# A change to a kernel

A Trainium2 kernel in Tile. Each change is traced through the code before it is run; then its result is given, and at the end why.

## The inputs

The reference program's inputs, by name, type and shape:

~~~text
x: float32 [4, 64, 64, 128]
L0_conv_in_proj_w: float32 [512, 128]
L0_conv_conv_w: float32 [256, 1, 3, 3]
L0_conv_conv_b: float32 [256]
L0_conv_x_proj_weight: float32 [4, 40, 256]
L0_conv_dt_projs_weight: float32 [4, 256, 8]
L0_conv_dt_projs_bias: float32 [4, 256]
L0_conv_A_logs: float32 [1024, 16]
L0_conv_Ds: float32 [1024]
L0_conv_out_norm_w: float32 [256]
L0_conv_out_norm_b: float32 [256]
L0_conv_out_proj_w: float32 [128, 256]
L1_conv_w1: float32 [128, 128, 16, 2]
L1_conv_w2: float32 [128, 128, 16, 2]
L1_conv_ff_w0: float32 [128, 512]
L1_conv_ff_b0: float32 [512]
L1_conv_ff_w1: float32 [512, 128]
L1_conv_ff_b1: float32 [128]
L1_conv_ln_g: float32 [128]
L1_conv_ln_b: float32 [128]
L2_conv_key_w: float32 [1, 16, 16, 9, 2]
L2_conv_key_skip_w: float32 [1, 16]
L2_conv_key_skip_b: float32 [16]
L2_conv_query_w: float32 [1, 16, 16, 9, 2]
L2_conv_query_skip_w: float32 [1, 16]
L2_conv_query_skip_b: float32 [16]
L2_conv_value_w: float32 [1, 16, 16, 9, 2]
L2_conv_value_skip_w: float32 [1, 16]
L2_conv_value_skip_b: float32 [16]
L2_conv_proj_w: float32 [16, 1, 32, 17, 2]
L2_conv_proj_skip_w: float32 [16, 1]
L2_conv_proj_skip_b: float32 [1]
L2_conv_norm1_g: float32 [1]
L2_conv_norm1_b: float32 [1]
L2_conv_attn_norm_g: float32 [1]
L2_conv_attn_norm_b: float32 [1]
L2_conv_norm2_g: float32 [1]
L2_conv_norm2_b: float32 [1]
L2_conv_mixer_w1: float32 [1, 1, 32, 17, 2]
L2_conv_mixer_skip_w1: float32 [1, 1]
L2_conv_mixer_skip_b1: float32 [1]
L2_conv_mixer_norm_g1: float32 [1]
L2_conv_mixer_norm_b1: float32 [1]
L2_conv_mixer_w2: float32 [1, 1, 32, 17, 2]
L2_conv_mixer_skip_w2: float32 [1, 1]
L2_conv_mixer_skip_b2: float32 [1]
L2_conv_mixer_norm_g2: float32 [1]
L2_conv_mixer_norm_b2: float32 [1]
L2_conv_mixer_out_g: float32 [1]
L2_conv_mixer_out_b: float32 [1]
L3_conv_qkv_w: float32 [384, 128]
L3_conv_qkv_b: float32 [384]
L3_conv_rpb: float32 [4, 13, 13]
L3_conv_proj_w: float32 [128, 128]
L3_conv_proj_b: float32 [128]
~~~

## The kernel

This version passes the check below. Parts that the changes do not touch are left out, as marked.

~~~python
import itertools
from contextlib import ExitStack
from copy import copy
import numpy as np
import concourse.bass as bass
import concourse.tile as tile
from concourse import mybir
from concourse.masks import make_identity
F32 = mybir.dt.float32
AF = mybir.ActivationFunctionType
ALU = mybir.AluOpType
AX = mybir.AxisListType
PSUM = bass.MemoryType.PSUM
P = 128
Q = 68
NB = 4
NT = 4096
DM = 128
NJ = NT // P
CH = 512
NCH = NT // CH
K4 = 4
WD = 32 * 129 * 16
NS = 16
class Shared:
# ... lines 26 to 36 left out
        self.nc.scalar.activation(r, var, AF.Sqrt, bias=self.eps5[: shape[0]])
        self.nc.vector.reciprocal(r, r)
        return r
    def group_norm(self, src, psum, small, keep=None, tag="gt"):
        nc = self.nc
        st = small.tile([P, NCH, 6], F32, name="gn_st")
        for c in range(NCH):
# ... lines 44 to 47 left out
            if keep is not None:
                nc.scalar.copy(keep[:, c * CH : (c + 1) * CH], ps)
# ... lines 50 to 67 left out
def layer0(sh, A, x_in, x_out, scr):
    tc, nc = sh.tc, sh.nc
    with ExitStack() as ctx:
        pool = lambda name, bufs, **kw: ctx.enter_context(tc.tile_pool(name=name, bufs=bufs, **kw))
        wp = pool("l0w", 1)
        tmp = pool("l0tmp", 2)
        small = pool("l0small", 2)
# ... lines 75 to 81 stand in the diff
        cols = wp.tile([P, 14], F32, name="cols")
        nc.sync.dma_start(cols, A["l0_cols"])
        conv_b = cols[:, 0:2]
        Ds = cols[:, 2:10].rearrange("p (k s) -> p k s", k=K4)
# ... lines 86 to 88 left out
        w_x = wp.tile([P, 2, K4, 48], F32, name="w_x")
        nc.sync.dma_start(w_x, A["x_proj"].rearrange("(s p) k c -> p s k c", p=P))
        w_dt = wp.tile([65, K4, 2 * P], F32, name="w_dt")
        nc.vector.memset(w_dt, 0.0)
        nc.sync.dma_start(w_dt[0:8], A["dt_proj"])
        nc.sync.dma_start(w_dt[64:65], A["dt_bias"])
        xds = [wp.tile([65, CH], F32, name=f"xd{n}") for n in range(2)]
        for xd in xds:
            nc.vector.memset(xd, 0.0)
            nc.vector.memset(xd[64:65, :], 1.0)
        def exp_rstd(pool, var, shape, tag):
            r = pool.tile(shape, F32, name=tag)
            nc.scalar.activation(r, var, AF.Ln, bias=sh.eps5[: shape[0]])
            nc.scalar.activation(r, r, AF.Exp, scale=-0.5)
# ... lines 103 to 121 left out
        for s in range(2):
            tap = taps[:, s]
            nc.vector.tensor_tensor(tap, tap, w_in[:, s : s + 1, :].to_broadcast([P, 9, P]), ALU.mult)
        tiles = lambda ap: ap.rearrange("(q p) d -> p q d", p=P)
        def before(b, bank, later):
            st = small.tile([P, NCH, 6], F32, name="gn_st")
            for c in range(NCH):
                yield "l"
                t = tmp.tile([P, 4, DM], F32, name="xs", tag="t2", bufs=4)
                nc.sync.dma_start(t, tiles(x_in(b)[c * CH : (c + 1) * CH, :]))
                yield "m"
                pt = bank("gn_ps")
                for q in range(4):
                    nc.tensor.transpose(pt[:, q * P : (q + 1) * P], t[:, q, :], sh.ident)
                later("dve", lambda c=c, pt=pt: nc.vector.bn_stats(st[:, c, :], pt))
            yield "m"
            s_, o_ = sh.group_scale(st, psm, small, "m", exp_rstd)
            for c in range(NCH):
                yield "l"
                r0, r1 = max(8 * c - 1, 0), min(8 * c + 9, 64)
                j0, j1 = r0 // 2, (r1 + 1) // 2
                t = tmp.tile([P, 6, DM], F32, name="xt", bufs=1)
                nc.sync.dma_start(t[:, 0 : j1 - j0], tiles(x_in(b)[j0 * P : j1 * P, :]))
                xn = tmp.tile([P, 10, 66], F32, name="xn")
                nc.gpsimd.memset(xn[:, :, 0:66:65], 0.0)
                if c == 0:
                    nc.gpsimd.memset(xn[:, 0, :], 0.0)
                if c == NCH - 1:
                    nc.gpsimd.memset(xn[:, 9, :], 0.0)
                for j in range(j0, j1, 3):
                    yield "m"
                    e = min(j + 3, j1)
                    pt = bank("x_ps")
                    for q in range(j, e):
                        nc.tensor.transpose(pt[:, (q - j) * P : (q - j + 1) * P], t[:, q - j0, :], sh.ident)
                    a, z = max(r0, 2 * j), min(r1, 2 * e)
                    later(
                        "dve",
# ... lines 160 to 162 left out
                        s_,
# ... lines 164 to 167 left out
                for s in range(2):
                    yield "z"
                    zp = bank("zp")
                    nc.tensor.matmul(zp, lhsT=w_in[:, 2 + s, :], rhs=xn[:, 1:9, 1:65], start=True, stop=True)
                    silu(zp, 0.0, 0.0, scr(f"z{b % 3}")[s, :, c * CH : (c + 1) * CH], later, (0, 0, 1))
                for s in range(2):
                    for t in range(9):
                        yield "c"
                        if t == 0:
                            pm = bank("cv")
# ... lines 178 to 185 left out
                    bias = conv_b[:, s : s + 1], conv_nb[:, s : s + 1]
                    xo = silu(pm, *bias, scr(f"xr{b % 2}")[s, :, c * CH : (c + 1) * CH], later, (0, 1, 2))
                    later("act0", by_columns, xo, scr(f"xw{b % 2}")[s], c, slots=4)
        def silu(v, bias, minus, dst, later, wait):
            e = tmp.tile([P, CH], F32, name="e", tag="t2", bufs=4)
            def product():
                nc.vector.scalar_tensor_tensor(e, v, bias, e, ALU.add, ALU.mult)
                nc.sync.dma_start(dst, e)
            later("act0", nc.scalar.activation, e, v, AF.Exp, scale=-1.0, bias=minus)
            later("act1", nc.scalar.activation, e, e, AF.Ln, bias=1.0, slots=1 + wait[0])
            later("act0" if wait[1] else "act2", nc.scalar.activation, e, e, AF.Exp, scale=-1.0, slots=1 + wait[1])
            later("dve", product, slots=1 + wait[2])
# ... lines 198 to 204 stand in the diff
                yield "l"
                rows = slice(c * CH, (c + 1) * CH)
                y = tmp.tile([P, 4, 2 * P], F32, name="yf", tag="t4", bufs=4)
                nc.sync.dma_start(y, tiles(scr(f"y2{b % 2}")[rows, :]))
                z = tmp.tile([P, 2, CH], F32, name="zf", tag="t4", bufs=4)
                nc.sync.dma_start(z, scr(f"z{b % 3}")[:, :, rows].rearrange("s p t -> p s t"))
# ... lines 211 to 214 left out
                later("act1", nc.scalar.activation, rs, mv[:, :, 1], AF.Ln, bias=sh.eps5)
                yield "n"
                nb = spare("nb")[:, 0:4]
                nc.scalar.activation(nb, rs, AF.Exp, scale=-0.5)
                for q in range(4):
                    later("dve", normed, y[:, q, :], mv[:, q, 0:1], nb[:, q : q + 1])
                yg = tmp.tile([P, 2, CH], F32, name="yg", bufs=2)
                for s in range(2):
                    yield "m"
                    pt = spare("pg")
                    for q in range(4):
                        nc.tensor.transpose(pt[:, q * P : (q + 1) * P], y[:, q, s * P : (s + 1) * P], sh.ident)
                    norm = dict(scale=on_w[:, s : s + 1], bias=on_b[:, s : s + 1])
                    later("act0", nc.scalar.activation, yg[:, s, :], pt, AF.Identity, **norm)
                yield "f"
                xr = tmp.tile([P, 4, DM], F32, name="xr", tag="t2", bufs=4)
                nc.sync.dma_start(xr, tiles(x_in(b)[rows, :]))
                nc.gpsimd.tensor_tensor(yg, yg, z, ALU.mult)
                yield "m"
                op = spare("op").rearrange("p (q d) -> p q d", q=4)
                for q in range(4):
                    for s in range(2):
                        nc.tensor.matmul(
                            op[:, q, :], lhsT=yg[:, s, q * P : (q + 1) * P], rhs=w_out[:, s, :], start=(s == 0), stop=(s == 1)
                        )
                later("dve", residual, b, rows, xr, op)
        def normed(y, mean, factor):
            nc.vector.scalar_tensor_tensor(y, y, mean, factor.to_broadcast([P, 2 * P]), ALU.subtract, ALU.mult)
        def residual(b, rows, xr, op):
            nc.vector.tensor_tensor(xr, xr, op, ALU.add)
            nc.sync.dma_start(tiles(x_out(b)[rows, :]), xr)
        def fetch(b, k, c):
            u = tmp.tile([P, 2, CH], F32, name="u")
            pc = NCH - 1 - c if k >= 2 else c
            nc.sync.dma_start(
                u, scr(f"xw{b % 2}" if k % 2 else f"xr{b % 2}")[:, :, pc * CH : (pc + 1) * CH].rearrange("s p t -> p s t")
# ... lines 251 to 286 stand in the diff
            return Bb
        spare = lambda name: psm.tile([P, CH], F32, name=name, tag="m")
        ring = [0]
        def any_bank(name):
            ring[0] += 1
            return spare(name) if ring[0] % 4 == 0 else psx.tile([P, CH], F32, name=name, tag="x")
        for _ in before(0, any_bank, lambda place, f, *a, slots=1, **kw: f(*a, **kw)):
            pass
# ... lines 295 to 307 stand in the diff
        def transposed():
            nonlocal copied
            todo, copied = copied, None
# ... lines 311 to 324 left out
            if todo is not None:
                products(*todo)
            if pt is not None:
                hT = tmp.tile([P, 4, 2 * P], F32, name="hT")
                copied = G, q, hT
                return lambda: nc.scalar.copy(hT, pt.rearrange("p j s d -> p j (s d)"))
            return lambda: None
        def products(G, q, hT):
            U = G["unit"]
            rev = U["rev"]
# ... lines 335 to 341 stand in the diff
                            t0 = (2 * e + r) * P
                            nc.tensor.matmul(
                                U["yT"][e][:, r, s * P : (s + 1) * P],
# ... lines 345 to 351 left out
            for j in range(4):
                jo = 3 - j if rev else j
                nc.tensor.matmul(
                    U["yT"][e][32 * jo : 32 * jo + 32, qo % 2, :],
# ... lines 356 to 362 left out
            if G["g"] == 3 and q % 2:
                y, k = U["y"], U["k"]
                ye = y[:, 2 * e : 2 * e + 2, :]
                if k == 1:
                    nc.scalar.copy(ye, U["yT"][e])
                else:
                    nc.vector.tensor_tensor(ye, ye, U["yT"][e], ALU.add)
                if k == 2:
                    for r in range(2):
                        nc.vector.bn_stats(U["st"][:, 4 * U["pc"] + 2 * e + r, 0, :], y[:, 2 * e + r, :])
                if q == 3:
                    nc.sync.dma_start(U["dst"](k), y)
# ... lines 375 to 381 stand in the diff
            todo.setdefault((slot + slots, place), []).append(lambda: f(*a, **kw))
        def flush(place, at=None):
            for f in todo.pop((slot if at is None else at, place), ()):
                f()
        def flush_all():
            for at in range(slot, slot + 6):
                for place in ("dve", "act0", "act1", "act2"):
                    flush(place, at)
        with tc.manual_schedule(engines=order):
            for i, (b, k, c) in enumerate(units):
                if i % per == 0:
                    ln_st = small.tile([P, NJ, 1, 6], F32, name="ln_st")
                    if b + 1 < NB:
                        sides.insert(0, Side(before(b + 1, spare, later), 17 + 8 * 23, NS * i, 28 * NS))
                rev = k >= 2
                pc = NCH - 1 - c if rev else c
                dst = lambda n, pc=pc, b=b: tiles(scr(f"y2{b % 2}" if n == 2 else f"y{n}")[pc * CH : (pc + 1) * CH, :])
                delta, du = ready
                if c == 0:
                    state = small.tile([P, 2, NS], F32, name="state")
# ... lines 402 to 408 stand in the diff
                    if q == 0:
                        B_now = Bb
                        if g < 3:
                            Bb = broadcast(bd, g + 1)
                        elif i + 1 < len(units):
                            Bb = broadcast(bd_next, 0)
                        h = tmp.tile([P, 2, CH, 4], F32, name="h", bufs=3)
                        G = dict(unit=unit, g=g, h=h, q=0)
# ... lines 417 to 438 stand in the diff
                        nc.sync.dma_start(W, Wd[g, 0 : P * CH].rearrange("(p t a) -> p t a", p=P, a=16))
                    if q == 3:
                        queue.append(G)
                        if c < NCH - 1:
                            nc.sync.dma_start(state[:, :, 4 * g : 4 * g + 4], h[:, :, CH - 1, :])
# ... lines 444 to 455 stand in the diff
                            src = scr("y3").rearrange("(w q r) d -> r w q d", w=64, r=2)
                            for r in range(2):
                                nc.sync.dma_start(y[64 * r : 64 * r + 64], src[r, :, 4 * c : 4 * c + 4, :])
                        elif k != 1:
                            nc.sync.dma_start(y, dst(1 if k == 3 else 0))
                    inside = [d for d in sides if d.inside]
                    free = n not in BUSY and not inside and slot >= taken
                    able = dict(f=False, l=False, m=free, n=free and n != 5, z=free and n != 5, c=free and n == 11)
                    for d in inside or [d for d in sides if able[d.need] and d.due(slot)][:1]:
                        taken = slot + dict(m=1, n=2, z=2, c=3)[d.need]
                        d.free_at = slot + 1
                        d.step()
                    for d in sides:
                        if d.need in ("f", "l") and d.due(slot):
                            if d.need == "l":
                                d.free_at = slot + 3
# ... lines 472 to 478 stand in the diff
                        for d in sides:
                            d.finish(flush_all)
                    if b + 1 < NB:
                        sides = [Side(after(b, ln_st, later, range(NCH)), 8 * 6, NS * (i + 1) + 8, (28 if b + 2 < NB else 22) * NS)]
                elif b == NB - 1 and i % per == 3 * per // 4:
                    done = [NS * (i + 1 + n) + 8 for n in range(NCH)]
                    sides.append(Side(after(b, ln_st, later, range(NCH - 1, -1, -1)), 8 * 6, done[0], 1, done))
            while queue or copied:
                transposed()()
            for d in sides:
                d.finish(flush_all)
class Side:
    def __init__(self, pieces, count, first, slots, loads=()):
        self.pieces, self.count, self.first, self.slots, self.loads = pieces, count, first, slots, list(loads)
        self.done, self.run, self.free_at = 0, 0, first
        self.need = next(pieces)
    @property
    def inside(self):
        return self.need == "c" and self.run % 9 > 0
    def due(self, slot):
        wait = self.need == "l" and self.loads and slot < self.loads[0]
        return not wait and slot >= self.free_at and self.done * self.slots <= (slot - self.first) * self.count
    def step(self):
        if self.need == "l" and self.loads:
            self.loads.pop(0)
        self.done += 1
        self.run = self.run + 1 if self.need == "c" else 0
        self.need = next(self.pieces, None)
# ... lines 507 to 511 left out
def layer1_weights(sh, A, wp):
# ... lines 513 to 525 left out
    w["rows"] = wp.tile([P, 3, P], F32, name="rows1")
    nc.scalar.dma_start(w["rows"], A["l1_rows"].partition_broadcast(P))
# ... lines 528 to 530 left out
def layer1_image(sh, w, pools, x_dram, x_out, x=None):
    nc = sh.nc
    big, tmp, small, ps = pools
    if x is None:
        x = big.tile([P, NJ, DM], F32, name="x1")
        load_image(nc, x, x_dram)
    s_, o_ = sh.group_norm(lambda j: x[:, j, :], ps, small, tag="a")
    o8 = small.tile([P, 1], F32, name="o8")
    nc.vector.tensor_scalar(o8, o_, 8.0, None, ALU.mult)
    hT = big.tile([P, NT], F32, name="hT", bufs=1)
    for axis in range(2):
        if axis == 0:
            xa = x
        else:
            xa = big.tile([P, NJ, DM], F32, name="xa", bufs=1)
# ... lines 546 to 572 stand in the diff
            for q in range(4):
                l0 = 4 * (4 * g + q)
                nc.tensor.transpose(pt[:, q, :], G[:, l0 : l0 + 4].rearrange("p l m c -> p (l m c)"), sh.ident)
            GT = tmp.tile([P, 4, P], F32, name="GT1")
            nc.scalar.copy(GT, pt)
            for q in range(0, 4, 2):
# ... lines 579 to 587 left out
                l0 = 4 * (4 * g + q)
                hv = hT.rearrange("p (h w) -> p h w", w=64)
                if axis == 0:
                    nc.vector.tensor_copy(hv[:, l0 : l0 + 8, :], ph)
                else:
                    hv = hv.rearrange("p h w -> p w h")[:, l0 : l0 + 8, :]
                    nc.vector.tensor_tensor(hv, hv, ph, ALU.add)
    for c in range(NCH):
# ... lines 596 to 621 left out
        xc = x[:, 4 * c : 4 * c + 4, :]
# ... lines 623 to 629 left out
def layer1(sh, A, x_in, x_out, l2w, wt):
    tc, nc = sh.tc, sh.nc
    with ExitStack() as ctx:
# ... lines 633 to 638 left out
        for b in range(NB):
            layer1_image(sh, w, pools, x_in(b), x_out(b), x if b == 0 else None)
            if b == 0:
                setup = pool("l2set", 1)
                later = layer2_weights(sh, A, l2w, setup, pools[3], wt)
        return later
def layer2_weights(sh, A, wp, setup, ps, wt):
# ... lines 646 to 660 left out
    rows = load("rows16", [P, 6, 16], A["l2_rows"].partition_broadcast(P), setup)
# ... lines 662 to 686 left out
    W = setup.tile([Q, 32, 16], F32, name="Wpv")
# ... lines 688 to 713 left out
    tt = nc.vector.tensor_tensor
# ... lines 715 to 739 left out
        self.nc, self.free, self.t, self.first = nc, {}, 0.0, None
# ... lines 741 to 752 left out
        self.free[name] = end
# ... lines 754 to 788 left out
def layer2_image(sh, w, pools, x_in, x_out, scr, wt, parity, beside):
    nc = sh.nc
    big, tmp, small, ps = pools
    T = [P, NJ, DM]
    C4 = [slice(8 * c, 8 * c + 8) for c in range(4)]
    scal = lambda n: w["scal"][:, n : n + 1]
    tt, ts = nc.vector.tensor_tensor, nc.vector.tensor_scalar
# ... lines 796 to 798 left out
    large = lambda name, shape=T: big.tile(shape, F32, name=name, tag="big", bufs=7)
    held = lambda shape, name: ps.tile(shape, F32, name=name, tag=f"held{parity}", bufs=1)
    def token_stats(src):
# ... lines 802 to 813 left out
        tt(d, st[:, :, 1:6:3], pm[:, 0, :].unsqueeze(2).to_broadcast([P, NJ, 2]), ALU.subtract)
# ... lines 815 to 820 left out
    def norm_scale(var, n, name):
        sc = col(name)
        nc.scalar.activation(sc, var, AF.Sqrt, bias=sh.eps5)
# ... lines 824 to 831 left out
    def affine(out, src, sc, sf, c):
        for j in range(8 * c, 8 * c + 8):
            if sf is None:
                nc.scalar.activation(out[:, j, :], src[:, j, :], AF.Copy, scale=sc[:, j : j + 1])
            else:
                nc.scalar.activation(
                    out[:, j, :], src[:, j, :], AF.Identity, scale=sc[:, j : j + 1], bias=sf[:, j : j + 1]
                )
    def by_rows(out, src, v, c, op):
        tt(out[:, C4[c], :], src[:, C4[c], :], v[:, C4[c]].unsqueeze(2).to_broadcast([P, 8, DM]), op)
    def dft_y(src):
        U = large("U2", [P, 2, 32, 64])
        for g in range(NJ // 4):
            pu = ps.tile([P, 4, P], F32, name="pu", tag="a")
            for q in range(4):
                nc.tensor.matmul(pu[:, q, :], lhsT=src[:, 4 * g + q, :], rhs=w["an"], start=True, stop=True)
            nc.scalar.copy(
                U.rearrange("p q r t -> p (q r) t")[:, :, 8 * g : 8 * g + 8],
                pu.rearrange("p j m -> p (j m)").rearrange("p (t k) -> p k t", t=8),
            )
            yield g == 7
        return U
    def synthesis(Z, put):
        def columns(g0):
            S = tmp.tile([P, 4, 2, P], F32, name="S2", bufs=3)
            for e in range(0, 4, 2):
# ... lines 858 to 867 left out
                nc.scalar.copy(S[:, e : e + 2].rearrange("p g q c -> p (g q c)"), pa.rearrange("p g m -> p (g m)"))
# ... lines 869 to 871 left out
        for g0 in range(0, 16, 4):
            S_next = columns(g0 + 4) if g0 < 12 else None
            for u in range(2):
                pb = ps.tile([P, 4, DM], F32, name="pb", tag="b")
                for q in range(2):
                    nc.tensor.matmul(
                        pb,
                        lhsT=w["bd"][64 * u : 64 * u + 64, q, :],
# ... lines 880 to 892 left out
    for c in range(NCH):
        pg = ps.tile([P, CH], F32, name="pg", tag="a")
# ... lines 895 to 898 left out
    s_, o_ = sh.group_scale(gst, ps, small, "a")
# ... lines 900 to 907 left out
    for n, c in enumerate(C4):
        xc = xg[:, c, :]
        tt(xc, xc, so[:, 0:1, :].to_broadcast([P, 8, DM]), ALU.mult)
        tt(xc, xc, so[:, 1:2, :].to_broadcast([P, 8, DM]), ALU.add)
        rows = slice(1024 * n, 1024 * n + 1024)
# ... lines 913 to 920 left out
    for n, v in enumerate((sc, sf)):
        for a in range(2):
            tt(
                M2[:, n, a],
                v.unsqueeze(2).to_broadcast([P, NJ, 2]),
                pick.unsqueeze(1).to_broadcast([P, NJ, 2]),
# ... lines 927 to 945 left out
    U = yield from dft_y(xg)
    Xs = own([P, 32, Q], "Xs", tmp)
    for g in range(8):
        px = ps.tile([64, 4, Q], F32, name="px", tag="b")
        for e in range(4):
            for q in range(2):
                nc.tensor.matmul(
                    px[:, e, :], lhsT=U[:, q, 4 * g + e, :], rhs=w["quad"][:, q, :], start=(q == 0), stop=(q == 1)
                )
        nc.scalar.activation(Xs[0:64, 4 * g : 4 * g + 4, :], px, AF.Copy, scale=scT[:64])
        if g == 0:
            dc = Xs[0:64, 0, 0:Q:51]
            tt(dc, dc, sfT[:64].to_broadcast([64, 2]), ALU.add)
        if g % 4 == 3:
            nc.sync.dma_start(Xs[64:128, 4 * g - 12 : 4 * g + 4, :], Xs[0:64, 4 * g - 12 : 4 * g + 4, :])
# ... lines 961 to 970 left out
    pG = held([64, 64], "pG")
    n_done = 0
    V_last = None
    for v, r0, r1 in ((1, 0, 8), (2, 8, 9), (0, 9, 16), (3, 16, 17), (0, 17, 24), (1, 24, 32), (None, 0, 0)):
        nr = r1 - r0
        if nr:
            V = tmp.tile([66, 8, 64], F32, name="V2", tag="S2", bufs=3)
            pv = ps.tile([66, nr, 64], F32, name="pv", tag="a")
            for q in range(2):
                nc.tensor.matmul(pv, lhsT=w["gram"][:, v, q, :], rhs=U[:, q, r0:r1, :], start=(q == 0), stop=(q == 1))
            nc.scalar.copy(V[:, :nr, :], pv)
        if V_last is not None:
            for e in range(V_last[1]):
                Ve = V_last[0][:, e, :]
                nc.tensor.matmul(pG, lhsT=Ve, rhs=Ve, start=(n_done == 0), stop=(n_done == 31))
                n_done += 1
        V_last = V, nr
        yield False
    pT = ps.tile([P, 5, 64], F32, name="pT", tag="a")
    for n in range(5):
# ... lines 991 to 996 left out
    Z = large("Z2", [P, 4, 16, 64])
    H = [P, 16, 64]
    for n, (t1, t2) in enumerate(((0, 1), (1, 0), (2, 3))):
        Zn, zt = Z[:, n], Z[:, 3]
        nc.gpsimd.tensor_tensor(
            zt, TT[:, t2 : t2 + 1, :].to_broadcast(H), w["W2"][:, n, :].unsqueeze(2).to_broadcast(H), ALU.mult
        )
        tt(Zn, TT[:, t1 : t1 + 1, :].to_broadcast(H), w["W1"][:, n, :].unsqueeze(2).to_broadcast(H), ALU.mult)
        if n == 2:
            tt(Zn, Zn, w["Wb"].unsqueeze(2).to_broadcast(H), ALU.add)
# ... lines 1007 to 1085 left out
    else:
        for g in range(4):
# ... lines 1088 to 1105 left out
            for pz, (_, _, Zn) in zip(pzs, beside):
                nc.scalar.copy(Zn[:, :, 8 * g : 8 * g + 8], pz.rearrange("p r t -> p t r"))
# ... lines 1108 to 1125 left out
    ts(B1, B1, scal(5), scal(6), ALU.add, ALU.mult)
    ts(B1, B1, scal(7), scal(9), ALU.add, ALU.add)
    yield False
    def spectral(src, mix):
        U = yield from dft_y(src)
        Zm = own([Q, 64, 32], "Zp", tmp)
        for g in range(4):
            px = ps.tile([Q, 32, 16], F32, name="pq", tag="b")
            for q in range(2):
                nc.tensor.matmul(
                    px, lhsT=w["quad"][:, q, :], rhs=U[:, q, :, 16 * g : 16 * g + 16], start=(q == 0), stop=(q == 1)
                )
            tt(
                Zm[:, 16 * g : 16 * g + 16, :],
                px.rearrange("p r t -> p t r"),
                mix.unsqueeze(1).to_broadcast([Q, 16, 32]),
                ALU.mult,
            )
            yield g == 3
        sp = large("sp")
        yield from synthesis(Zm, lambda u, g0, p: nc.scalar.copy(at(sp, u, g0), p))
        return sp
    m = large("m")
    for c in range(4):
        by_rows(m, z, A2, c, ALU.mult)
# ... lines 1151 to 1193 left out
    for n, c in enumerate(C4):
        rows = slice(1024 * n, 1024 * n + 1024)
# ... lines 1196 to 1202 left out
def layer2(sh, w, wp, x_in, x_out, scr, wt):
    tc, nc = sh.tc, sh.nc
    with ExitStack() as ctx:
        pool = lambda name, bufs, **kw: ctx.enter_context(tc.tile_pool(name=name, bufs=bufs, **kw))
        ps = pool("l2ps", 3, space=PSUM)
# ... lines 1208 to 1213 left out
        tmp, small, big = pool("l2tmp", 1), pool("l2small", 1), pool("l2big", 1)
# ... lines 1215 to 1218 left out
        free = [0, 1]
# ... lines 1220 to 1226 left out
def layer3(sh, A, x_in, out, v_pads):
    tc, nc = sh.tc, sh.nc
    tt = nc.vector.tensor_tensor
    with ExitStack() as ctx:
# ... lines 1231 to 1243 left out
        scale = 32**-0.5
# ... lines 1245 to 1256 left out
        big, tmp, small = pool("l3big", 2), pool("l3tmp", 2), pool("l3small", 4)
# ... lines 1258 to 1261 left out
        def front(b):
            ring = itertools.count()
            def bank(name):
# ... lines 1265 to 1273 left out
            for c in range(NCH):
                pg = bank("pg3")
# ... lines 1276 to 1280 left out
            s_, o_ = sh.group_scale(st, psM, small, "m")
            yield
            for c in range(0, NT, NT // 2):
                xc = xn[:, c : c + NT // 2]
                nc.vector.tensor_scalar(xc, xc, s_, o_, ALU.mult, ALU.add)
            yield
            for c in range(NCH):
                pv = bank("pv3").rearrange("p (q d) -> p q d", q=4)
# ... lines 1289 to 1298 left out
                rows = v_pads[b % 2][3 + 8 * c : 11 + 8 * c, 3:67, :].rearrange("(q r) c d -> r c q d", r=2)
# ... lines 1300 to 1302 left out
            for c in range(NCH):
# ... lines 1304 to 1307 left out
                nc.scalar.activation(
# ... lines 1309 to 1311 left out
                    bias=w["qkv_b"][:, 1:2],
                )
                yield
        def queries(b, by):
            pq = psM.tile([P, CH], F32, name="pq3", tag="m")
            nc.tensor.matmul(
                pq, lhsT=w["qkv"][:, 0:P], rhs=image[b][1][:, by * CH : (by + 1) * CH], start=True, stop=True
            )
            q = tmp.tile([P, 8, 64], F32, name="q3")
            nc.scalar.activation(
# ... lines 1322 to 1324 left out
                bias=qb,
                scale=scale,
            )
            V = tmp.tile([98, 8, 2, P], F32, name="V3", bufs=3)
            for bx in range(8):
                for half in range(2):
                    r0 = 8 * by + 7 * half
# ... lines 1332 to 1340 left out
        def project(b, by, OT):
            pj = psM.tile([P, 4, DM], F32, name="pj3", tag="m")
            for q in range(4):
                nc.tensor.matmul(
                    pj[:, q, :],
                    lhsT=OT[:, 2 * q : 2 * q + 2, :].rearrange("p r c -> p (r c)"),
                    rhs=w["proj"],
                    start=True,
                    stop=True,
                )
            ot = tmp.tile([P, 4, DM], F32, name="ot3")
            tt(ot, pj, w["proj_b"].unsqueeze(1).to_broadcast([P, 4, DM]), ALU.add)
            tt(ot, ot, image[b][0][:, 4 * by : 4 * by + 4, :], ALU.add)
            nc.sync.dma_start(out(b)[by * CH : (by + 1) * CH, :].rearrange("(q p) d -> p q d", p=P), ot)
        engines = {mybir.EngineType.PE, mybir.EngineType.Activation, mybir.EngineType.DVE, mybir.EngineType.Pool}
        units = {}
        later = []
        pieces = iter(())
        with tc.manual_schedule(engines=engines):
            for _ in front(0):
                pass
            rows = {0: queries(0, 0)}
            for s in range(NU + 6):
# ... lines 1364 to 1379 left out
                if s < NU:
                    q, V = rows[s // 4]
# ... lines 1382 to 1408 left out
                later = []
                if s - 5 in units:
# ... lines 1411 to 1426 left out
                    if o2 == 3:
                        OT = tmp.tile([P, 8, 64], F32, name="OT")
# ... lines 1429 to 1444 left out
def network(tc, A, out):
    nc = tc.nc
    with ExitStack() as ctx:
        const = ctx.enter_context(tc.tile_pool(name="const", bufs=1))
        dram = ctx.enter_context(tc.tile_pool(name="dram", bufs=1, space=bass.MemoryType.DRAM))
        sh = Shared(tc, const, A)
        x1, x2, x3 = ([dram.tile([NT, DM], F32, name=f"x{n}_{b}") for b in range(NB)] for n in (1, 2, 3))
        scr = [dram.tile([NT, DM], F32, name=f"scr{n}") for n in range(4)]
        wt = dram.tile([32, 2, 8 * Q], F32, name="wt2")
        l0 = {n: dram.tile([NT, 2 * P], F32, name=f"l0_{n}") for n in ("y0", "y1", "y20", "y21", "y3")}
        l0 |= {n: dram.tile([2, P, NT], F32, name=f"l0_{n}") for n in ("xr0", "xr1", "xw0", "xw1", "z0", "z1", "z2")}
        l0 |= {f"W{n}": dram.tile([4, WD], F32, name=f"l0_W{n}") for n in ("00", "01", "10", "11")}
        l0 |= {f"B{n}": dram.tile([NS, CH], F32, name=f"l0_B{n}") for n in range(3)}
        layer0(sh, A, lambda b: A["x"][b], lambda b: x1[b], l0.__getitem__)
        l2w = ctx.enter_context(tc.tile_pool(name="l2w", bufs=1))
# ... lines 1460 to 1463 left out
def constants():
# ... lines 1465 to 1475 left out
    quad = np.zeros((2, 128, 4, 17))
# ... lines 1477 to 1484 left out
    gram = np.stack([full] * 4)
# ... lines 1486 to 1496 left out
    bd = np.stack([np.kron(np.eye(2), np.cos(th).T), np.kron(np.eye(2), np.sin(th).T)])
# ... lines 1498 to 1520 left out
def lay_out(i):
# ... lines 1522 to 1563 left out
    def quad(blocks):
# ... lines 1565 to 1613 left out
def kernel(**inputs):
# ... lines 1615 to 1618 left out
    for name, a in {**constants(), **lay_out({k: np.asarray(v) for k, v in inputs.items()})}.items():
        arrays[f"in_{name}"] = a
        A[name] = nc.dram_tensor(f"in_{name}", a.shape, mybir.dt.from_np(a.dtype), kind="ExternalInput").ap()
# ... lines 1622 to 1626 left out
~~~

## The check

Each version is built for the chip and then run in the instruction-level simulator with its race detector on. The run must end, and the outputs must be finite and agree with the reference within bounds. A version can fail by a data race, a semaphore race, a deadlock, NaN or inf, wrong values, a read of memory that it has not written, or a refusal by the build. The simulator fills memory that was never written with NaN and refuses most reads of bytes that still belong to an earlier tile. Tile gives a tile its slot at its first write; tiles of one tag take their slots in the order in which the code first writes them, while other ready work may be reordered; a deadlock over slots is found when the kernel is built.

## Change 1, to the kernel above

~~~diff
--- before.py
+++ after.py
@@ -75,7 +75,7 @@
         ps = pool("l0ps", 1, space=PSUM)
         psx = pool("l0psx", 3, space=PSUM)
         psm = pool("l0psm", 1, space=PSUM)
-        psy = pool("l0psy", 1, space=PSUM)
+        psy = pool("l0psy", 2, space=PSUM)
         nc.scalar.preload_act_table_set("natural_log_exp_and_others")
         w_in = wp.tile([P, 4, P], F32, name="w_in")
         nc.sync.dma_start(w_in, A["in_proj"].rearrange("i (m d) -> i m d", d=P))
@@ -198,7 +198,7 @@
             return e
         def by_columns(xo, dst, c):
             xw = tmp.tile([P, 64, 8], F32, name="xw", tag="t2", bufs=4)
-            nc.scalar.copy(xw, xo.rearrange("p (h w) -> p w h", w=64))
+            nc.scalar.copy(xw.rearrange("p w h -> p h w"), xo.rearrange("p (h w) -> p h w", w=64))
             nc.sync.dma_start(dst.rearrange("p (w h) -> p w h", h=64)[:, :, 8 * c : 8 * c + 8], xw)
         def after(b, st, later, bands):
             for c in bands:
@@ -251,36 +251,40 @@
             )
             return u, (u[:, :, ::-1] if k >= 2 else u)
         def inputs(k, c, u, par):
-            xd_ps = spare("xd_ps")[0:48, :]
+            xd, bd, Wd = xds[c % 2], scr(f"B{(NCH * k + c) % 3}"), scr(f"W{k // 2}{par}")
+            delta = tmp.tile([P, 2, CH], F32, name="delta")
+            du = tmp.tile([P, 2, CH], F32, name="du")
+            bank = {}
+            def project():
+                bank["x"] = psy.tile([P, CH], F32, name="xd_ps", tag="y")[0:48, :]
+                for s in range(2):
+                    nc.tensor.matmul(bank["x"], lhsT=w_x[:, s, k, :], rhs=u[:, s, :], start=(s == 0), stop=(s == 1))
+            def rows():
+                nc.scalar.copy(xd[0:24, :], bank["x"][0:24, :])
+                nc.sync.dma_start(bd, xd[8:24, :])
+            def blocks():
+                Ct = tmp.tile([48, 32, 16], F32, name="Ct")[32:48]
+                nc.scalar.copy(Ct, bank["x"][32:48, :].rearrange("n (a t) -> n t a", t=32))
+                for g in range(4):
+                    flat = Wd[g, 496 : 496 + 32 * 127 * 16] if k >= 2 else Wd[g]
+                    cells = flat.rearrange("(t m a) -> t m a", t=32, a=16)[:, 0:97:32, :].rearrange("t n a -> n t a")
+                    nc.sync.dma_start(cells, Ct[4 * g : 4 * g + 4])
+            def step(s):
+                bank[s] = spare("dp")
+                nc.tensor.matmul(bank[s], lhsT=w_dt[:, k, s * P : (s + 1) * P], rhs=xd, start=True, stop=True)
+            def grown(s):
+                nc.scalar.activation(delta[:, s, :], bank[s], AF.Exp)
+            def logged(s):
+                nc.scalar.activation(delta[:, s, :], delta[:, s, :], AF.Ln, bias=1.0)
+            def limited(s):
+                nc.vector.scalar_tensor_tensor(delta[:, s, :], delta[:, s, :], 88.0, bank[s], ALU.min, ALU.max)
+            def weigh():
+                nc.gpsimd.tensor_tensor(du, delta, u, ALU.mult)
+            do = dict(x=project, xc=rows, cc=blocks, du=weigh)
             for s in range(2):
-                nc.tensor.matmul(xd_ps, lhsT=w_x[:, s, k, :], rhs=u[:, s, :], start=(s == 0), stop=(s == 1))
-            yield
-            xd = xds[c % 2]
-            nc.scalar.copy(xd[0:24, :], xd_ps[0:24, :])
-            yield
-            Ct = tmp.tile([48, 32, 16], F32, name="Ct")[32:48]
-            nc.scalar.copy(Ct, xd_ps[32:48, :].rearrange("n (a t) -> n t a", t=32))
-            bd = scr(f"B{(NCH * k + c) % 3}")
-            nc.sync.dma_start(bd, xd[8:24, :])
-            Wd = scr(f"W{k // 2}{par}")
-            for g in range(4):
-                flat = Wd[g, 496 : 496 + 32 * 127 * 16] if k >= 2 else Wd[g]
-                cells = flat.rearrange("(t m a) -> t m a", t=32, a=16)[:, 0:97:32, :].rearrange("t n a -> n t a")
-                nc.sync.dma_start(cells, Ct[4 * g : 4 * g + 4])
-            yield bd, Wd
-            delta = tmp.tile([P, 2, CH], F32, name="delta")
-            for s in range(2):
-                dp = spare("dp")
-                nc.tensor.matmul(dp, lhsT=w_dt[:, k, s * P : (s + 1) * P], rhs=xd, start=True, stop=True)
-                yield
-                nc.scalar.activation(delta[:, s, :], dp, AF.Exp)
-                nc.scalar.activation(delta[:, s, :], delta[:, s, :], AF.Ln, bias=1.0)
-                yield
-                nc.vector.scalar_tensor_tensor(delta[:, s, :], delta[:, s, :], 88.0, dp, ALU.min, ALU.max)
-                yield
-            du = tmp.tile([P, 2, CH], F32, name="du")
-            nc.gpsimd.tensor_tensor(du, delta, u, ALU.mult)
-            yield delta, du
+                for name, f in dict(d=step, e=grown, l=logged, m=limited).items():
+                    do[f"{name}{s}"] = lambda s=s, f=f: f(s)
+            return do, (delta, du), bd, Wd
         def broadcast(bd, g):
             Bb = tmp.tile([P, 4, CH], F32, name="Bb", bufs=3)
             nc.sync.dma_start(Bb, bd[4 * g : 4 * g + 4, :].partition_broadcast(P))
@@ -295,13 +299,12 @@
         units = [(b, k, c) for b in range(NB) for k in (1, 3, 0, 2) for c in range(NCH)]
         per = len(units) // NB
         u, v = fetch(*units[0])
-        coming = inputs(*units[0][1:], v, 0)
-        next(coming)
-        next(coming)
-        bd, Wd = next(coming)
+        do, ready, bd, Wd = inputs(*units[0][1:], v, 0)
+        for name in ("x", "xc"):
+            do[name]()
         Bb = broadcast(bd, 0)
-        for ready in coming:
-            pass
+        for name in ("cc", "d0", "e0", "l0", "m0", "d1", "e1", "l1", "m1", "du"):
+            do[name]()
         LAG = 7
         queue = []
         copied = None
@@ -335,7 +338,7 @@
             qo = 3 - q if rev else q
             e = qo // 2
             if U["yT"][e] is None:
-                U["yT"][e] = psy.tile([P, 2, 2 * P], F32, name=f"yT{e}")
+                U["yT"][e] = psy.tile([P, 2, 2 * P], F32, name="yT", tag="y")
                 if U["k"] == 0:
                     for r in range(2):
                         for s in range(2):
@@ -375,7 +378,8 @@
         order = {mybir.EngineType.PE, mybir.EngineType.Activation, mybir.EngineType.DVE, mybir.EngineType.Pool}
         sides = []
         taken = 0
-        BUSY = range(6, 11)
+        BUSY = range(6,11)
+        TABLE = {(5, 'pe'): ('x',), (6, 'act0'): ('xc',), (7, 'act0'): ('cc',), (7, 'pe'): ('d0',), (8, 'act0'): ('e0',), (9, 'act0'): ('l0',), (10, 'dve'): ('m0',), (10, 'pe'): ('d1',), (11, 'act0'): ('e1',), (12, 'act0'): ('l1',), (13, 'dve'): ('m1',), (13, 'pool'): ('du',)}
         todo = {}
         slot = 0
         def later(place, f, *a, slots=1, **kw):
@@ -402,7 +406,11 @@
                     nc.gpsimd.memset(state, 0.0)
                 unit = dict(k=k, rev=rev, pc=pc, u=u, yT=[None, None], started=set(), st=ln_st, dst=dst)
                 Ws = unit["Ws"] = {}
-                coming = None
+                do = None
+                def steps(n, place):
+                    if do is not None:
+                        for name in TABLE.get((n, place), ()):
+                            do[name]()
                 for n in range(NS):
                     slot = NS * i + n
                     g, q = divmod(n, 4)
@@ -417,22 +425,18 @@
                     dB = tmp.tile([P, 2, CH], F32, name="dB", bufs=3)
                     nc.gpsimd.tensor_tensor(dB, du, B_now[:, q : q + 1, :].to_broadcast([P, 2, CH]), ALU.mult)
                     flush("dve")
-                    if i + 1 < len(units) and n in (9, 11):
-                        next(coming)
+                    steps(n, "dve")
                     for s in range(2):
                         dA = psx.tile([P, CH], F32, name="dA", tag="x")
                         nc.scalar.activation(dA, delta[:, s, :], AF.Exp, scale=A_neg[:, k, s, n : n + 1])
                         nc.vector.tensor_tensor_scan(
                             h[:, s, :, q], dA, dB[:, s, :], state[:, s, n : n + 1], ALU.mult, ALU.add
                         )
-                        if s == 0 and i + 1 < len(units):
-                            if n in (7, 8, 10):
-                                next(coming)
-                        elif n == 7 and i + 1 < len(units):
-                            bd_next, Wd_next = next(coming)
+                        steps(n, f"act{s}")
                         flush(f"act{s}")
                     copy = transposed() if slot >= LAG else (lambda: None)
                     copy()
+                    steps(n, "act2")
                     flush("act2")
                     if q == 2:
                         W = Ws[g] = tmp.tile([P, 32, 16], F32, name="W", bufs=4)
@@ -444,12 +448,9 @@
                     if i + 1 < len(units):
                         if n == 1:
                             u_next, v_next = fetch(*units[i + 1])
-                        if n == 6:
-                            coming = inputs(*units[i + 1][1:], v_next, (i + 1) % 2)
-                        if n in (6, 7, 9):
-                            next(coming)
-                        if n == 13:
-                            ready = next(coming)
+                            do, ready_next, bd_next, Wd_next = inputs(*units[i + 1][1:], v_next, (i + 1) % 2)
+                    steps(n, "pe")
+                    steps(n, "pool")
                     if n == 10:
                         y = unit["y"] = tmp.tile([P, 4, 2 * P], F32, name="y", tag="t4", bufs=4)
                         if k == 0:
@@ -472,7 +473,7 @@
                             d.step()
                     sides = [d for d in sides if d.need]
                 if i + 1 < len(units):
-                    u, bd, Wd = u_next, bd_next, Wd_next
+                    u, bd, Wd, ready = u_next, bd_next, Wd_next, ready_next
                 if i % per == per - 1:
                     slot += 1
                     if b + 1 < NB:
@@ -546,27 +547,26 @@
             xv = x_dram.rearrange("(h w2 w1) d -> w1 h w2 d", w1=2, w2=32)
             for q in range(2):
                 nc.sync.dma_start(xa[64 * q : 64 * q + 64], xv[q])
-        U = tmp.tile([P, 64, 3, 16], F32, name="U1", bufs=1)
+        U = tmp.tile([P, 3, 16, 64], F32, name="U1", bufs=1)
         for g in range(NJ // 4):
             pu = ps.tile([P, 4 * 96], F32, name="pu", tag="a")
             for q in range(4):
                 nc.tensor.matmul(pu[:, q * 96 : q * 96 + 96], lhsT=xa[:, 4 * g + q, :], rhs=w["an"], start=True, stop=True)
             nc.scalar.activation(
-                U[:, 8 * g : 8 * g + 8].rearrange("p l c m -> p (l c m)"), pu, AF.Identity, scale=s_
+                U.rearrange("p c m l -> p (c m) l")[:, :, 8 * g : 8 * g + 8],
+                pu.rearrange("p (l k) -> p k l", l=8),
+                AF.Identity,
+                scale=s_,
             )
-        nc.vector.tensor_scalar(U[:, :, 1, 0], U[:, :, 1, 0], o8, None, ALU.add)
+        nc.vector.tensor_scalar(U[:, 1, 0, :], U[:, 1, 0, :], o8, None, ALU.add)
         G = tmp.tile([P, 64, 16, 2], F32, name="G1", bufs=1)
         wm = w["w1"] if axis == 0 else w["w2"]
         for g in range(4):
             pg = ps.tile([P, 4, 2, 64], F32, name="pg", tag="b")
             for q in range(4):
                 m = 4 * g + q
-                nc.tensor.matmul(
-                    pg[:, q], lhsT=wm[:, m, 0, :], rhs=U[:, :, 1:3, m].rearrange("p l c -> p c l"), start=True, stop=False
-                )
-                nc.tensor.matmul(
-                    pg[:, q], lhsT=wm[:, m, 1, :], rhs=U[:, :, 0:2, m].rearrange("p l c -> p c l"), start=False, stop=True
-                )
+                nc.tensor.matmul(pg[:, q], lhsT=wm[:, m, 0, :], rhs=U[:, 1:3, m, :], start=True, stop=False)
+                nc.tensor.matmul(pg[:, q], lhsT=wm[:, m, 1, :], rhs=U[:, 0:2, m, :], start=False, stop=True)
             nc.vector.tensor_copy(G.rearrange("p l m c -> p m c l")[:, 4 * g : 4 * g + 4], pg)
         for g in range(4):
             pt = ps.tile([P, 4, P], F32, name="pt", tag="a")
~~~

### Trace

1. The hunks, in order.
- `psy` goes from 1 to 2 bufs.
- `by_columns` copies through `xw.rearrange("p w h -> p h w")`.
- `inputs` becomes a dictionary of closures. `xd_ps` moves from `psm` to `psy` tag "y"; `dp` stays `spare("dp")`, that is `psm` tag "m".
- The prologue calls the closures by name.
- `yT0` and `yT1` become "yT" under tag "y".
- `BUSY` keeps its values, and `TABLE` is new.
- `steps` replaces the `next(coming)` calls. `inputs` is called at n == 1, and `ready` is taken over at the end of the unit.
- Layer 1: `U` becomes `[P, 3, 16, 64]`, with its writer and readers re-indexed.

2. PSUM count. Before, `psy` held two default tags (yT0, yT1) at 1 buf each. After, it holds one tag "y" at 2 bufs. Both are two banks, since `[P, 2, 256]` and `[P, 512]` fp32 are 2 KiB each. The total does not grow.

3. `by_columns`. The destination view is `[P, 8, 64]` and the source `p (h w) -> p h w` is `[P, 8, 64]`. Element (h, w) lands at xw[w, h], as before. The output is in SBUF, and the step of 8 elements along the row is legal.

4. Can tag "y" stall with three users? Slot 7 transposes G0 q0, and slot 8 computes its products. For unit i, the first `yT` is first written at n=8 and the second at n=10. G3 q1 is multiplied at n=5 of the next unit and evacuates the first `yT` inside `products`. G3 q3 at n=7 evacuates the second.
`(5, 'pe'): ('x',)` comes after `transposed()` in the same slot, so `xd_ps` finds the first `yT` already read out. Its own readers are `xc` at n=6 and `cc` at n=7, both on ACT, and the next unit's first `yT` comes at n=8. Two banks serve this order, and every release comes earlier in each engine's program order. In the prologue, `x`, `xc` and `cc` finish with the tag before any `yT`.

5. Names and moved reads. `inputs` at n=1 only creates tile objects; slots are given at first write. `bd_next` exists from n=1, its DMA is issued by `rows` at n=6, and it is read by `broadcast(bd_next, 0)` at n=12 (g=3, q=0). `delta` is first written at n=8 and `du` at n=13. The last unit leaves `do = None`, and `steps` tests it. These close.

6. Tag "m" of `psm`, one bank. The order within a slot is flush("dve"), steps dve, then act0, act1, `transposed()`, act2, pe, pool, then the sides.
`d0` writes its bank at n=7 pe; `e0` reads it at n=8 and `m0` at n=10 dve. `d1` takes the bank at n=10 pe, after `m0`, which is fine. `d1`'s bank is read by `e1` at n=11 act0 and finally by `m1` at `(13, 'dve')`, since `limited` has `bank[s]` as an operand. So the bank is held from n=10 until DVE reaches n=13.

7. Who else writes tag "m" in that time? Sides take `spare` when `free = n not in BUSY and not inside and slot >= taken`. `BUSY = range(6,11)` excludes only 6 to 10, so n=11 and n=12 are open. In the old code `m1` ran in the dve step of n=11, ahead of that slot's sides, so the range covered the whole hold. The new hold runs two slots longer.

8. Does a side really take the bank at n=11? Unit 0, i=0: `Side(before(1, spare, later), 17 + 8 * 23, 0, 448)`, so count = 201 and due means done*448 <= slot*201.
- Slot 0: need "l" is due (done 0). The DMA is issued, done=1, free_at=3, need "m".
- Slot 3: 448 <= 603. n=3 is free, "m" runs, done=2, taken=4.
- Slot 4: 896 > 804, not due.
- Slot 5: 896 <= 1005, so "l" runs; done=3, free_at=8, need "m".
- "m" needs 1344 <= 201*slot, so slot 7, but 7 to 10 are in BUSY.
- Slot 11: free, 1344 <= 2211, taken=4, no inside. "m" runs.

The printed test and `free_at` match this count. A shift would leave the same pattern to recur in later units.

9. What slot 11 emits: `pt = bank("gn_ps")` is `spare`, so four PE transposes into tag "m", then `later("dve", ... bn_stats(..., pt))` with slots=1, keyed to slot 12. The PE transposes must wait for release of `bank[1]`, whose last accessor is `m1`.

10. Is there a way out on DVE? DVE order: flush("dve") at slot 12 emits bn_stats on `pt`; then the scans of n=12; then at slot 13 `m1`. `tc.manual_schedule(engines=order)` names DVE and PE, so no reordering moves `m1` ahead, and the Trainium skill's PSUM page gives VectorE's queue as strict FIFO.
The chain is: bn_stats (DVE, slot 12) waits for the transposes (PE, slot 11); these wait for the bank of `d1`; the bank waits for `m1` (DVE, slot 13), which sits behind bn_stats. That is a cycle.

11. Is a convolution start at n=11 a cycle too? The tap waits for `m1`, but its readers come about nine slots later. `l1` is emitted on act0 at n=12 ahead of the `hT` copy that depends on PE, so `m1` can proceed. This only stalls.
A "z" piece at n=11 is different. Its Exp, flushed on act0 of n=12, precedes the `dA` of s=1, whose scan precedes `m1`. That is another cycle.

12. Layer 1. `pu` is 384 columns = 8 l × 48 k, and the destination `p (c m) l` sliced to 8 is `[P, 48, 8]`, matching `p k l`. The bias add `U[:, 1, 0, :]` covers 64 l, as before. The operands `U[:, 1:3, m, :]` are `[P, 2, 64]` and match `pg[:, q]`. Nothing is read unwritten.

13. Weighing. The shared `psy` bank, the copies and the layer 1 layout hold. The one-bank "m" tag is held over n=11 and n=12 while sides may claim it, and already in unit 0 a claim with a DVE reader at slot 12 precedes the releasing `m1` at slot 13. The cycle follows from fixed program order, and a slot deadlock is found at build. The forecast is a deadlock.

Verdict before the run: it deadlocks (chance of passing: 4 in 100).

### Result

The version deadlocked.

~~~text
DeadlockException: Deadlock detected!
Tile xt_3291 (needed by I-3292, InstDMACopy from kernel.py::144) is waiting for a slot of tag 'xt' (without tag= or offset=, a tile's tag is its name) of pool 'l0tmp' (bufs=1); all of that tag's slots are held by xt_2028.
Tile gn_ps_1058 (needed by I-1059, InstMatmult from kernel.py::135) is waiting for a slot of tag 'm' of pool 'l0psm' (bufs=1); all of that tag's slots are held by dp_1030.
Tile Bb_1282 (needed by I-1283, InstDMACopy from kernel.py::290) is waiting for a slot of tag 'Bb' (without tag= or offset=, a tile's tag is its name) of pool 'l0tmp' (bufs=3); all of that tag's slots are held by Bb_1063, Bb_1172, Bb_951.
Tile W_1363 (needed by I-1364, InstDMACopy from kernel.py::443) is waiting for a slot of tag 'W' (without tag= or offset=, a tile's tag is its name) of pool 'l0tmp' (bufs=4); all of that tag's slots are held by W_1028, W_1141, W_1251, W_921.
Tile xs_1539 (needed by I-1540, InstDMACopy from kernel.py::131) is waiting for a slot of tag 't2' of pool 'l0tmp' (bufs=4); all of that tag's slots are held by xs_1091, xs_1199, xs_1309, xs_909.
Tile u_1672 (needed by I-1673, InstDMACopy from kernel.py::249) is waiting for a slot of tag 'u' (without tag= or offset=, a tile's tag is its name) of pool 'l0tmp' (bufs=2); all of that tag's slots are held by u_1224, u_858.
If the tiles on a line above must be live at the same time, raise bufs= for their tag or give some of them another tag.
  line 1623, in kernel: with tile.TileContext(nc) as tc:
~~~

## Trying a fix

Steps 6 to 10 found it: gn_ps_1058 waits for tag 'm' of 'l0psm', held by dp_1030, the bank of d1. The repair moves m1 back to (11, 'dve'), ahead of that slot's sides; widening BUSY to cover n=11 would bar every convolution start.

~~~diff
--- before.py
+++ after.py
@@ -380,5 +380,5 @@
         taken = 0
         BUSY = range(6,11)
-        TABLE = {(5, 'pe'): ('x',), (6, 'act0'): ('xc',), (7, 'act0'): ('cc',), (7, 'pe'): ('d0',), (8, 'act0'): ('e0',), (9, 'act0'): ('l0',), (10, 'dve'): ('m0',), (10, 'pe'): ('d1',), (11, 'act0'): ('e1',), (12, 'act0'): ('l1',), (13, 'dve'): ('m1',), (13, 'pool'): ('du',)}
+        TABLE = {(5, 'pe'): ('x',), (6, 'act0'): ('xc',), (7, 'act0'): ('cc',), (7, 'pe'): ('d0',), (8, 'act0'): ('e0',), (8, 'act1'): ('l0',), (9, 'dve'): ('m0',), (9, 'pe'): ('d1',), (10, 'act0'): ('e1',), (10, 'act1'): ('l1',), (11, 'dve'): ('m1',), (13, 'pool'): ('du',)}
         todo = {}
         slot = 0
~~~

Both dp banks now lie between n=7 pe and n=11 dve, and BUSY closes 6 to 10 to the sides, so a claim at n=11 follows m1 in program order. Each Exp, Ln and limit still follows its producer, and du stays last. No space total changes. The remaining risk is a fault hidden behind this one, chiefly in the shared tag "y", where x follows the evacuation at n=5 and cc precedes the yT of n=8. That count closes. Chance of passing: 88 in 100.

The patched version passed the check.

The run confirms that with `m1` at `(11, 'dve')` no slot cycle is left; it was not run on a chip. The patch cures the fault for the check. It gives up part of the change: the dp steps from `l0` to `m1` return to earlier slots, so each Ln shares its Exp's slot. Barring needs "m", "n" and "z" at n = 11 and 12, while leaving "c" at 11, is another place, untried.

## Why change 1 failed

The message shows `gn_ps_1058` waiting for a full tag. Such a tile waits for its holder's last use, here the read by `m1`, and `tc.manual_schedule(engines=order)` keeps that reader in its place on DVE. Before the change `m1` was issued in the DVE step of n = 11, ahead of that slot's sides, so `BUSY` covered every slot in which a side could have claimed the bank between `d1` and `m1`.

On a chip. The build stops while the instructions are being ordered, so no program exists and nothing reaches a chip.

The trace in hindsight. The verdict was right. Steps 6 to 10 reached the real cause; step 10, putting `bn_stats` at slot 12 ahead of `m1` at 13, decided it.

Step 7 is false in "runs two slots longer". The old hold ran from n = 9 pe to n = 11 dve and the new one from 10 to 13: it ends two slots later but lasts one slot longer.

The second cycle of step 11, a "z" piece at n = 11, is not run; the patched version lacks it, since `m1` is already issued. Steps 4 and 11 lean partly on left-out lines. The patched version keeps step 4's sharing of `psy` and passed, so that sharing brings no deadlock in the order it was run in.

To carry over. When a table moves the last reader of a one-buffer PSUM tag to a later slot, recheck the list of slots barred to other claimants. Ask whether the claimant, or work that waits for it, would stand on any engine ahead of that last reader or of something the reader needs.
